# A change to a kernel

A Trainium2 kernel in raw Bass. Each change is traced through the code before it is run; then its result is given, and at the end why.

## The inputs

From the reference program:

~~~python
kernel_name = 'mk_xattn_seq_d4_seqx_r8_57d083'
~~~

The reference program's inputs, by name, type and shape:

~~~text
x: float32 [4, 256, 256]
ctx_2048: float32 [4, 256, 256]
mask_BxS2_bf1: bool [4, 256]
mask_Bx1xSxS2_ff0: float32 [4, 1, 256, 256]
L0_xattn_ln1_scale: float32 [256]
L0_xattn_ln1_offset: float32 [256]
L0_xattn_wq1: float32 [256, 2048]
L0_xattn_bq1: float32 [2048]
L0_xattn_wk1: float32 [256, 2048]
L0_xattn_bk1: float32 [2048]
L0_xattn_wv1: float32 [256, 2048]
L0_xattn_bv1: float32 [2048]
L0_xattn_wo1: float32 [2048, 256]
L0_xattn_bo1: float32 [256]
L0_xattn_bias_k1: float32 [1, 1, 16, 128]
L0_xattn_bias_v1: float32 [1, 1, 16, 128]
L0_xattn_ln2_scale: float32 [256]
L0_xattn_ln2_offset: float32 [256]
L0_xattn_wq2: float32 [256, 2048]
L0_xattn_bq2: float32 [2048]
L0_xattn_wk2: float32 [256, 2048]
L0_xattn_bk2: float32 [2048]
L0_xattn_wv2: float32 [256, 2048]
L0_xattn_bv2: float32 [2048]
L0_xattn_wo2: float32 [2048, 256]
L0_xattn_bo2: float32 [256]
L0_xattn_bias_k2: float32 [1, 1, 16, 128]
L0_xattn_bias_v2: float32 [1, 1, 16, 128]
L0_xattn_ln_mlp_scale: float32 [256]
L0_xattn_ln_mlp_offset: float32 [256]
L0_xattn_w_fc1: float32 [256, 1024]
L0_xattn_b_fc1: float32 [1024]
L0_xattn_w_fc2: float32 [1024, 256]
L0_xattn_b_fc2: float32 [256]
L1_xattn_ln1_w: float32 [256]
L1_xattn_ln1_b: float32 [256]
L1_xattn_ln2_w: float32 [256]
L1_xattn_ln2_b: float32 [256]
L1_xattn_maa_x: float32 [256]
L1_xattn_maa_w1: float32 [256, 160]
L1_xattn_maa_w2: float32 [5, 32, 256]
L1_xattn_maa_stack: float32 [5, 256]
L1_xattn_time_decay: float32 [256]
L1_xattn_decay_w1: float32 [256, 64]
L1_xattn_decay_w2: float32 [64, 256]
L1_xattn_faaaa: float32 [32, 8]
L1_xattn_Wr: float32 [256, 256]
L1_xattn_Wk: float32 [256, 256]
L1_xattn_Wv: float32 [256, 256]
L1_xattn_Wg: float32 [256, 256]
L1_xattn_Wo: float32 [256, 256]
L1_xattn_gn_w: float32 [256]
L1_xattn_gn_b: float32 [256]
L1_xattn_ffn_maa_k: float32 [256]
L1_xattn_ffn_maa_r: float32 [256]
L1_xattn_ffn_Wk: float32 [256, 256]
L1_xattn_ffn_Wr: float32 [256, 256]
L1_xattn_ffn_Wv: float32 [256, 256]
L2_xattn_Wq: float32 [256, 256]
L2_xattn_Wk: float32 [256, 256]
L2_xattn_Wv: float32 [256, 256]
L2_xattn_Wo: float32 [256, 256]
L2_xattn_ln_gamma: float32 [256]
L2_xattn_ln_beta: float32 [256]
L2_xattn_gate: float32 [1]
L3_xattn_Wq: float32 [256, 256]
L3_xattn_bq: float32 [256]
L3_xattn_Wk: float32 [256, 64]
L3_xattn_bk: float32 [64]
L3_xattn_Wv: float32 [256, 64]
L3_xattn_bv: float32 [64]
L3_xattn_Wo: float32 [256, 256]
L3_xattn_bo: float32 [256]
L3_xattn_gamma: float32 [256]
L3_xattn_beta: float32 [256]
~~~

## The kernel

This version passes the check below. Parts that the changes do not touch are left out, as marked.

~~~python
from contextlib import ExitStack
import numpy as np
import concourse.bass as bass
from concourse import mybir
F32 = mybir.dt.float32
F32R = mybir.dt.float32r
U8 = mybir.dt.uint8
ALU = mybir.AluOpType
ACT = mybir.ActivationFunctionType
AX = mybir.AxisListType
P = 128
B, S, D = 4, 256, 256
TOK = B * S
NT = TOK // P
NC = D // P
# ... lines 16 to 34 left out
class Chip:
    def __init__(self, nc, stack):
        self.nc = nc
        def sb(name, shape, dt=F32):
            return stack.enter_context(nc.sbuf_tensor(name, shape, dt))
# ... lines 40 to 46 left out
        self.psum = stack.enter_context(nc.psum_tensor("psum", [P, 8, BANK], F32))
        self.semaphores = []
    def semaphore(self, name):
# ... lines 50 to 56 left out
    def vec(self, name, c, i=0):
        r = VROWS[name] + i
        return self.vecs[:, c, r:r + 1]
def tiles_of(dram):
    return dram.rearrange("b (u p) d -> p (b u) d", p=P)
class LayerNorm:
    def __init__(self, chip, stack, tag, rows, scale_of, offset_of, eps, hi=None, lo=None, plain=None, bank=0, room=None):
        sb = lambda n, s: stack.enter_context(chip.nc.sbuf_tensor(f"{tag}_{n}", s, F32))
        self.tag, self.chip, self.rows, self.scale_of, self.offset_of, self.eps = tag, chip, rows, scale_of, offset_of, float(eps)
        self.hi, self.lo, self.plain, self.bank, self.ready = hi, lo, plain, bank, None
        self.xn, self.full = room if room else (sb("normed", [P, NT, D]), sb("full", [P, 4, BANK]) if hi is not None else None)
        self.bn, self.mv, self.ve, self.rstd = sb("bn", [P, NT, 6]), sb("mean_var", [P, NT, 2]), sb("var_eps", [P, NT]), sb("rstd", [P, NT])
        self.stats, self.aggr, self.var_ok, self.rstd_ok, self.normed, self.turned, self.full_ok, self.hi_ok, self.turned_out = (
            chip.semaphore(f"{tag}_{n}") for n in ("stats", "aggr", "var_ok", "rstd_ok", "normed", "turned", "full_ok", "hi_ok", "turned_out"))
    def piece(self, t, n):
        return t[:, n % 2, (n // 2) * HALF:(n // 2 + 1) * HALF]
    def gpsimd(self, pool):
        for h in range(2):
            four = slice(4 * h, 4 * h + 4)
            pool.wait_ge(self.var_ok, h + 1)
            pool.tensor_tensor(self.rstd[:, four], self.ve[:, four], self.chip.expo[:, four], ALU.pow).then_inc(self.rstd_ok, 1)
        if self.hi is not None:
            for n in (0, 2):
                pool.wait_ge(self.hi_ok, n + 1)
                pool.tensor_tensor(self.piece(self.lo, n), self.full[:, n, :], self.piece(self.hi, n).bitcast(F32), ALU.subtract)
    def statistics(self, dve, h):
        if self.ready:
            dve.wait_ge(self.ready[0], self.ready[1] + 2 * h + 2)
        for j in range(4 * h, 4 * h + 4):
            dve.bn_stats(self.bn[:, j, :], self.rows[:, j, :]).then_inc(self.stats, 1)
        for j in range(4 * h, 4 * h + 4):
            dve.wait_ge(self.stats, j + 1)
            dve.bn_aggr(self.mv[:, j, :], self.bn[:, j, :]).then_inc(self.aggr, 1)
        dve.wait_ge(self.aggr, 4 * h + 4)
        dve.tensor_scalar(self.ve[:, 4 * h:4 * h + 4], self.mv[:, 4 * h:4 * h + 4, 1], self.eps, None, ALU.add).then_inc(self.var_ok, 1)
    def normalise(self, dve, h):
        dve.wait_ge(self.rstd_ok, h + 1)
        for j in range(4 * h, 4 * h + 4):
            dve.tensor_scalar(self.xn[:, j, :], self.rows[:, j, :], self.mv[:, j, 0:1], self.rstd[:, j:j + 1], ALU.subtract, ALU.mult).then_inc(self.normed, 1)
# ... lines 96 to 102 left out
    def tensor(self, pe):
        for n in range(4):
            half, c = n // 2, n % 2
            pe.wait_ge(self.normed, half * 4 + 4)
            for t in range(4):
                mm = pe.transpose(self.chip.psum[:, self.bank + n, t * P:(t + 1) * P], self.xn[:, half * 4 + t, c * P:(c + 1) * P], self.chip.ident[:, :])
            mm.then_inc(self.turned, 1)
    def scalar(self, act):
        for n in range(4):
            half, c = n // 2, n % 2
            src = self.chip.psum[:, self.bank + n, :]
            act.wait_ge(self.turned, n + 1)
            if self.hi is not None:
                act.activation(self.full[:, n, :], src, ACT.Identity, scale=self.scale_of(c), bias=self.offset_of(c)).then_inc(self.full_ok, 1)
            else:
                act.activation(self.plain(c, half), src.rearrange("p (b s) -> p b s", b=2), ACT.Identity, scale=self.scale_of(c), bias=self.offset_of(c)).then_inc(self.turned_out, 1)
def run_layernorm(chip, ln, prefetch=None, turns=(), vector_then=None, scalar_then=None):
    ps = chip.psum
    t_full, t_read = chip.semaphore(f"{ln.tag}_also_turned"), chip.semaphore(f"{ln.tag}_also_read")
    jobs = [(rows, out, n) for rows, out in turns for n in range(4)]
    bank = lambda k: ps[:, (4 + k) % 8, :]
    with chip.nc.Block() as block:
        if prefetch:
            block.sync(prefetch)
        block.gpsimd(ln.gpsimd)
        @block.tensor
        def _(pe):
            for k, (rows, _out, n) in enumerate(jobs):
                for t in range(4):
                    mm = pe.transpose(bank(k)[:, t * P:(t + 1) * P], rows[:, (n % 2) * 4 + t, (n // 2) * P:(n // 2 + 1) * P], chip.ident[:, :])
                mm.then_inc(t_full, 1)
            if jobs:
                pe.wait_ge(t_read, len(jobs))
            ln.tensor(pe)
        @block.scalar
        def _(act):
            for k, (_rows, out, n) in enumerate(jobs):
                act.wait_ge(t_full, k + 1)
                act.activation(out[:, n // 2, (n % 2) * HALF:(n % 2 + 1) * HALF], bank(k), ACT.Copy).then_inc(t_read, 1)
            ln.scalar(act)
            if scalar_then:
                scalar_then(act)
        @block.vector
        def _(dve):
            ln.statistics(dve, 0)
            ln.statistics(dve, 1)
            ln.normalise(dve, 0)
            ln.normalise(dve, 1)
            ln.cut(dve)
            if vector_then:
                vector_then(dve)
QUAD = 4
NQ = H0 // QUAD
HB = B // 2
HT = HALF // P
# ... lines 158 to 189 left out
def stage_layer0(chip, d, raw, prefetch):
    nc, ps = chip.nc, chip.psum
# ... lines 192 to 205 left out
    with ExitStack() as st:
        sb = lambda n, s, t=F32: st.enter_context(nc.sbuf_tensor(f"a_{n}", s, t))
        sem = lambda n: chip.semaphore(f"a_{n}")
# ... lines 209 to 220 left out
        one = sb("ones", [P, 2])
# ... lines 222 to 227 left out
        bn, mv, ve, rstd = sb("ln_bn", [P, HT, 6]), sb("ln_mean_var", [P, HT, 2]), sb("ln_var_eps", [P, HT]), sb("ln_rstd", [P, HT])
# ... lines 229 to 251 left out
        two = lambda ap: ap.rearrange("p (b s) -> p b s", b=HB)
        def later(order, what, steps):
# ... lines 254 to 264 left out
        with nc.Block() as block:
            @block.sync
            def _(sp):
                def weights(n, j):
# ... lines 269 to 281 left out
                    dst = raw[n][:, :, :]
                    if j == LOOPS and n == 'v':
                        dst = dst.rearrange("p c (f n) -> p (c f) n", n=D)
# ... lines 285 to 385 left out
            def _(pe):
# ... lines 387 to 403 left out
                for i in range(-1, LOOPS + 1):
                    for s in ORDER[i]:
# ... lines 406 to 410 left out
                        if k == 'C':
                            half = i + 1
# ... lines 413 to 514 left out
            def _(act):
# ... lines 516 to 524 left out
                for i in range(-1, LOOPS + 1):
                    for s in act_order(ORDER[i]):
                        k, m = s[0], int(s[1])
                        n = USE.get((i, s))
                        if k == 'E':
# ... lines 530 to 533 left out
                            for q in range(2):
                                act.activation(prob[:, m % 4, q, 0:S + 1], s_bank(g)[:, q, 0:S + 1], ACT.Exp,
                                               bias=negm[:, m % 4, q:q + 1], accum_out=tot[:, m % 4, q:q + 1]).then_inc(s_exp, 1)
# ... lines 537 to 574 left out
            def _(dve):
# ... lines 576 to 612 left out
                for i in range(-1, LOOPS + 1):
                    e = event_of(i)
                    t0 = e % 2 * HT
                    for s in dve_order(ORDER[i]):
# ... lines 617 to 665 left out
                        elif k in 'QK':
# ... lines 667 to 671 left out
                            else:
                                dve.scalar_tensor_tensor(k_lo[:, m, :, 0:S], two(acc(n)), hv(att_of(i + 1), 1)[:, hh:hh + 1], k_hi[:, m, :, 0:S].bitcast(F32),
                                                         ALU.add, ALU.subtract).then_inc(acc_free, 1)
                                if m == QUAD - 1:
                                    key_columns(i + 1)
                        elif k == 'V':
                            dve.wait_ge(acc_hi, HI[i, s] + 1)
                            dve.tensor_tensor(v_lo[:, m, :], acc(n), v_hi[:, m, :].bitcast(F32), ALU.subtract).then_inc(acc_free, 1)
                        elif k == 'A':
                            hh = head(i, m)
                            dve.wait_ge(acc_hi, HI[i, s] + 1)
                            dve.scalar_tensor_tensor(c_lo[:, m, :], acc(n), hv(att_of(i), 4)[:, hh:hh + 1], c_hi[:, m, :].bitcast(F32),
                                                     ALU.add, ALU.subtract).then_inc(acc_free, 1)
# ... lines 685 to 687 left out
                        elif k == 'B':
# ... lines 689 to 697 left out
                            dve.tensor_tensor(bvo[0:H0, a, :], bvo[0:H0, a, :], acc(n)[0:H0, 0:D], ALU.add).then_inc(acc_free, 1)
                        elif k == 'O':
                            rows = slice(half_of(i - 1) * HT + 2 * m, half_of(i - 1) * HT + 2 * m + 2)
                            dve.wait_ge(acc_full, n + 1)
                            dve.tensor_tensor(chip.x[:, rows, :], chip.x[:, rows, :], acc(n).rearrange("p (j n) -> p j n", j=2), ALU.add).then_inc(acc_free, 1)
                        elif k == 'F':
                            j = m + (8 if i == LOOPS else 0)
                            dst = [u_of(a, c, m) for a, c in ((q_hi, k_hi), (q_lo, k_lo))]
                            dve.wait_ge(acc_hi, HI[i, s] + 1)
                            dve.tensor_copy(dst[0], two(u[:, j % UB, :])).then_inc(acc_free, 1)
                            dve.wait_ge(acc_free, n + 1)
                            dve.tensor_tensor(dst[1], two(u[:, j % UB, :]), dst[0].bitcast(F32), ALU.subtract).then_inc(u_ok, 1)
                        elif k == 'G':
                            half = m // 2
                            rows = slice(half * HT + 2 * (m % 2), half * HT + 2 * (m % 2) + 2)
                            dve.wait_ge(acc_full, n + 1)
                            dve.wait_ge(b2_ok, half + 1)
                            dve.tensor_tensor(chip.x[:, rows, :], chip.x[:, rows, :], acc(n).rearrange("p (j n) -> p j n", j=2), ALU.add).then_inc(acc_free, 1)
E1 = 256
H1, S1 = 32, 8
KM = 32
NMIX = 5
KD = 64
L1_WEIGHTS = ['Wr', 'Wk', 'Wv', 'Wg', 'Wo', 'ffn_Wk', 'ffn_Wr', 'ffn_Wv']
R1 = S + 1
def layer1_memory(chip, st, d, raw):
    nc = chip.nc
    sb = lambda n, s: st.enter_context(nc.sbuf_tensor(f"r_{n}", s, F32))
    place = [raw[n][:, :, i * E1:(i + 1) * E1] for n in 'qkv' for i in range(2)] + [raw['o'][:, 2 * i:2 * i + 2, :] for i in range(2)]
    w = dict(zip(L1_WEIGHTS, place))
    m = {'w': w, 'maa_w1': sb("maa_w1", [P, NC, NMIX * KM]), 'maa_w2': sb("maa_w2", [P, E1]), 'maa_w2e': sb("maa_w2e", [KM, E1]),
         'decay_w1': sb("decay_w1", [P, NC, KD]), 'decay_w2': sb("decay_w2", [KD, E1]),
         's0': sb("s0", [P, NC, B, S1]), 'ld': chip.semaphore("ld_layer1")}
    ld = m['ld']
    count = [0]
    def load(sp):
        def go(dst, src):
            sp.dma_start(dst, src).then_inc(ld, 16)
            count[0] += 16
        for b in range(B):
            go(m['s0'][:, :, b, :], d['ctx_2048'][b, 2:2 + S1, :].rearrange("r (q e) -> (r q) e", e=S1).rearrange("(c p) e -> p c e", p=P))
        go(m['maa_w1'][:, :, :], d['L1_xattn_maa_w1'].rearrange("(c p) n -> p c n", p=P))
        go(m['maa_w2'][:, :], d['L1_xattn_maa_w2'][0:4].rearrange("i k n -> (i k) n"))
        go(m['maa_w2e'][:, :], d['L1_xattn_maa_w2'][4])
        go(m['decay_w1'][:, :, :], d['L1_xattn_decay_w1'].rearrange("(c p) n -> p c n", p=P))
        go(m['decay_w2'][:, :], d['L1_xattn_decay_w2'])
        for n in L1_WEIGHTS:
# ... lines 745 to 751 stand in the diff
    with ExitStack() as st:
        sb = lambda n, s, t=F32: st.enter_context(nc.sbuf_tensor(f"mix_{n}", s, t))
        sem = lambda n: chip.semaphore(f"mix_{n}")
        sx = sb("shift", [P, NC, B, S])
        first = sb("first", [P, NC, B, S])
        lowA, lowB = sb("lowA", [P, TOK]), sb("lowB", [KM, TOK])
        scaled = sb("scaled", [P, 2, NC, TOK])
        mixed = sb("mixed", [P, 3, NC, TOK])
        e1 = sb("e1", [P, 2, BANK])
        th = sb("th", [P, 2, BANK])
        same = sb("same_head", [P, P])
        dmask = sb("d_mask", [P, S1])
        spread = sb("spread", [P, S1, P], F32R)
        gather = sb("gather", [P, S1, P])
# ... lines 766 to 772 stand in the diff
        ruk, ru = first, mixed[:, 0]
        z = [mixed[:, 2], sx[:, :, :, :].rearrange("p c b s -> p c (b s)")]
        att, sq = scaled[:, 0], scaled[:, 1]
        dec = flat(first[0:KD, 0, :, :])
# ... lines 777 to 785 stand in the diff
        issue = [key for u in uses if u[0] not in turn.values() for key in [u[:2]] + ([(turn[u[0]], u[1])] if u[0] in turn else [])]
        made = {key: i + 1 for i, key in enumerate(issue)}
        nth = lambda i: sum(u[2] == uses[i][2] for u in uses[:i + 1])
        last_read = lambda i: made[('d1', 1) if ORDER[i - 3] == 'w' else ('p' + ORDER[i - 3], 3)]
# ... lines 790 to 804 stand in the diff
        bh = lambda n: slice(2 * (n % 2), 2 * (n % 2) + 2)
        kv_of = lambda c: ps[:, 2 * c:2 * c + 2, :].rearrange("p h n -> p (h n)")
        cm_first, cm_shifted, cm_mixed, k_full, relu_ok, kk_ok, r_full, tanh_ok, o2_full, t_ok = (
            chip.semaphore(f"cm_{n}") for n in ("first", "shifted", "mixed", "k_full", "relu_ok", "kk_ok", "r_full", "tanh_ok", "v_full", "t_ok"))
        sx2, xr = wT, first
        xk = rT[:, :, :].rearrange("p c (b s) -> p c b s", s=S)
        kk = state[:, 0].rearrange("p c b s -> p c (b s)")
        tanh_r = state[:, 1].rearrange("p c b s -> p (c b s)").rearrange("p (t n) -> p t n", n=D)
        gated_v = scaled[:, 0].rearrange("p c n -> p (c n)").rearrange("p (t n) -> p t n", n=D)
        two = lambda q: slice(2 * q, 2 * q + 2)
        def channel_mix_vector(dve):
            def mix(dst, name, h):
                for c in range(NC):
                    dve.wait_ge(cm_shifted, 2 * h + c + 1)
                    dve.scalar_tensor_tensor(dst[:, c, two(h), :], sx2[:, c, two(h), :], chip.vec(name, c), xe[:, c, two(h), 1:R1], ALU.mult, ALU.add).then_inc(cm_mixed, 1)
            def square(c, h):
                dve.wait_ge(relu_ok, 2 * h + c + 1)
                n = 2 * c + h
                dve.scalar_tensor_tensor(kk[:, c, half(n)], ps[:, n, :], 0.0, kk[:, c, half(n)], ALU.max, ALU.mult).then_inc(kk_ok, 1)
            dve.wait_ge(cm_first, 1)
            for h in range(2):
                dve.wait_ge(ln.turned_out, 2 * h + 2)
                for c in range(NC):
                    dve.tensor_tensor(sx2[:, c, two(h), :], xe[:, c, two(h), 0:S], xe[:, c, two(h), 1:R1], ALU.subtract).then_inc(cm_shifted, 1)
# ... lines 829 to 835 left out
            for q in range(4):
                dve.wait_ge(o2_full, q + 1)
                dve.wait_ge(tanh_ok, q + 1)
                dve.scalar_tensor_tensor(gated_v[:, two(q), :], tanh_r[:, two(q), :], 1.0, ps[:, 2 * (q % 2) + q // 2, :].rearrange("p (j n) -> p j n", j=2), ALU.add, ALU.mult).then_inc(t_ok, 1)
                dve.wait_ge(t_ok, q + 1)
                dve.scalar_tensor_tensor(chip.x[:, two(q), :], gated_v[:, two(q), :], 0.5, chip.x[:, two(q), :], ALU.mult, ALU.add)
        def channel_mix_scalar(act):
            for h in range(2):
                for c in range(NC):
                    n = 2 * c + h
                    act.wait_ge(k_full, 2 * h + c + 1)
                    act.activation(kk[:, c, half(n)], ps[:, n, :], ACT.Relu).then_inc(relu_ok, 1)
                for q in (2 * h, 2 * h + 1):
                    act.wait_ge(r_full, q + 1)
                    act.activation(tanh_r[:, two(q), :], ps[:, 4 + q, :].rearrange("p (j n) -> p j n", j=2), ACT.Tanh, scale=0.5).then_inc(tanh_ok, 1)
        def channel_mix_tensor(pe):
            for h in range(2):
                pe.wait_ge(cm_mixed, 4 * h + 2)
                for c in range(NC):
                    n = 2 * c + h
                    for k in range(NC):
                        mm = pe.matmul(ps[:, n, :], w['ffn_Wk'][:, k, c * P:(c + 1) * P], flat(xk[:, k, two(h), :]), start=k == 0, stop=k == NC - 1)
                    mm.then_inc(k_full, 1)
                pe.wait_ge(cm_mixed, 4 * h + 4)
                pe.wait_ge(ln.turned_out, 4)
                for t in range(4 * h, 4 * h + 4):
                    for k in range(NC):
                        mm = pe.matmul(ps[:, 4 + t // 2, (t % 2) * D:(t % 2 + 1) * D], xr[:, k, t // 2, (t % 2) * P:(t % 2 + 1) * P], w['ffn_Wr'][:, k, :], start=k == 0, stop=k == NC - 1)
                    if t % 2:
                        mm.then_inc(r_full, 1)
            for t in range(NT):
                q = t // 2
                if t % 4 == 0:
                    pe.wait_ge(kk_ok, 2 * (t // 4) + 2)
                for k in range(NC):
                    mm = pe.matmul(ps[:, 2 * (q % 2) + q // 2, (t % 2) * D:(t % 2 + 1) * D], kk[:, k, t * P:(t + 1) * P], w['ffn_Wv'][:, k, :], start=k == 0, stop=k == NC - 1)
# ... lines 872 to 877 stand in the diff
                    n, bank = num[key], bank_of(key)
                    prior = [i for i in range(n) if bank_of(uses[i][:2]) == bank]
                    if prior:
                        pe.wait_ge(act_free if uses[prior[-1]][2] == 'act' else dve_free, nth(prior[-1]))
                    return ps[:, bank, :]
                def product(key, weight, cols, src, rows=P):
                    out = begin(key)[0:rows, :]
                    for c in range(NC):
                        mm = pe.matmul(out, weight[:, c, cols], src(c), start=c == 0, stop=c == NC - 1)
                    mm.then_inc(full, 1)
                def spread_values(e, c):
                    if c == 0:
# ... lines 890 to 904 stand in the diff
                    if key == ('pg', 0):
# ... lines 906 to 918 stand in the diff
                        else:
                            lhs, rhs = m['maa_w2e'][:, c * P:(c + 1) * P], lowB[:, half(n)]
                        tile = (KM * i, 0) if i < 4 else (0, 0)
                        pe.matmul(out, lhs, rhs, start=True, stop=True, tile_position=tile).then_inc(full, 1)
                    elif what == 'd1':
                        if n == 0:
                            pe.wait_ge(mix_dve, 1)
                            pe.wait_ge(mix_pool, 1)
                        product(key, m['decay_w1'], slice(0, KD), lambda c: mixed[:, 0, c, half(n)], KD)
                    elif what == 'd2':
                        pe.wait_ge(dec_ok, 2)
                        out = begin(key)
                        pe.matmul(out, m['decay_w2'][:, (n // 2) * P:(n // 2 + 1) * P], dec[:, half(n)], start=True, stop=True).then_inc(full, 1)
                    else:
# ... lines 933 to 936 left out
                        product(key, w['W' + what[1]], slice((n // 2) * P, (n // 2 + 1) * P), lambda c: mixed[:, i % 3, c, half(n)])
                def gather_outputs(g, cs):
                    for c in cs:
                        pe.wait_ge(z_ok, NC * g + c + 1)
                        for n in (2 * c, 2 * c + 1):
                            mm = pe.matmul(ps[:, 4 + n, :], gather[:, g, :], z[g % 2][:, c, half(n)], start=g == 0, stop=g == S1 - 1)
                            if g == S1 - 1:
                                mm.then_inc(g_full, 1)
                    if g < S1 - 1 and 1 in cs:
                        mm.then_inc(g_full, 1)
                def gather_bonus(n):
                    if n == 0:
                        pe.wait_ge(centre_ok, 1)
                    pe.wait_ge(ru_v, n // 2 + 1)
                    pe.matmul(ps[:, 4 + n, :], centre[:, :], att[:, n // 2, half(n)], start=False, stop=False)
                for e in range(2, S1):
                    spread_values(e, 0)
                    if e == S1 - 1:
                        gather_outputs(e - LATE, range(NC))
# ... lines 956 to 962 stand in the diff
                        pe.wait_ge(ru_read, 4)
                    if e < S1 - 1:
                        gather_outputs(e - LATE, range(NC))
                    if e >= 5:
                        gather_bonus(e - 5)
                gather_bonus(3)
                gather_outputs(S1 - 2, range(NC))
                gather_outputs(S1 - 1, range(NC))
                for n in range(4):
                    pe.wait_ge(sq_ok, n + 1)
                    pe.matmul(ps[:, n, :], same[:, :], sq[:, n // 2, half(n)], start=True, stop=True).then_inc(var_full, 1)
                for t in range(NT):
# ... lines 975 to 977 left out
                        if t == 0:
                            pe.wait_ge(log_ok, 4)
                    for c in range(NC):
                        mm = pe.matmul(ps[:, t // 2, (t % 2) * D:(t % 2 + 1) * D], z[0][:, c, t * P:(t + 1) * P], w['Wo'][:, c, :], start=c == 0, stop=c == NC - 1)
                    if t % 2:
                        mm.then_inc(o_full, 1)
                ln.tensor(pe)
# ... lines 985 to 997 stand in the diff
                for e in range(S1):
                    dve.tensor_scalar(spread[:, e, :], same[:, :], dmask[:, e:e + 1], None, ALU.mult).then_inc(spread_ok, 1)
                dve.scalar_tensor_tensor(centre[:, :], same[:, :], -1.0 / S1, chip.ident[:, :], ALU.mult, ALU.add).then_inc(centre_ok, 1)
                for e in range(S1):
                    dve.tensor_scalar(gather[:, e, :], same[:, :], -1.0 / S1, None, ALU.mult).then_inc(gather_low, 1)
                for e in range(S1):
                    dve.wait_ge(gather_low, e + 1)
                    dve.tensor_scalar(gather[:, e, e:P:S1], same[:, e:P:S1], 1.0 - 1.0 / S1, None, ALU.mult).then_inc(gather_ok, 1)
                def scale(i, x, n):
                    c, h = ch(n)
                    dve.wait_ge(full, made['m' + x, n])
                    dve.scalar_tensor_tensor(batches(scaled[:, i % 2, c, half(n)]), batches(ps[:, bank_of(('m' + x, n)), :]),
                                             chip.vec('L1_xattn_maa_stack', c, MIX[x]), sx[:, c, bh(n), :], ALU.add, ALU.mult).then_inc(dve_free, 1)
                def values_low(c):
                    dve.wait_ge(v_hi_ok, c + 1)
                    dve.tensor_tensor(v_lo[:, c, :, 0:R1], vT[:, c, :, :], v_hi[:, c, :, 0:R1].bitcast(F32), ALU.subtract).then_inc(v_lo_ok, 1)
                for i, x in enumerate(ORDER):
# ... lines 1015 to 1035 stand in the diff
                        if (e, c) == LAST:
                            dve.wait_ge(g_full, S1 - 2)
# ... lines 1038 to 1048 stand in the diff
                    dve.scalar_tensor_tensor(att[:, n // 2, half(n)], ps[:, 4 + n, :], chip.vec('L1_xattn_gn_w', n // 2), sq[:, n // 2, half(n)], ALU.mult, ALU.mult).then_inc(gn_ok, 1)
# ... lines 1050 to 1055 stand in the diff
                    norm(i)
                    if i:
                        gate(i - 1)
                gate(3)
                dve.tensor_copy(xe[:, :, :, 0:1], chip.vecs[:, :, PREV:PREV + B].unsqueeze(3)).then_inc(cm_first, 1)
                for q in range(4):
                    dve.wait_ge(o_full, q + 1)
                    dve.scalar_tensor_tensor(chip.x[:, 2 * q:2 * q + 2, :], ps[:, q, :].rearrange("p (j n) -> p j n", j=2), 0.5,
                                             chip.x[:, 2 * q:2 * q + 2, :], ALU.mult, ALU.add).then_inc(x_ok, 1)
                    if q % 2:
                        ln.statistics(dve, q // 2)
                for h in range(2):
                    ln.normalise(dve, h)
                channel_mix_vector(dve)
            @block.gpsimd
            def _(pool):
# ... lines 1072 to 1078 stand in the diff
                pool.wait_ge(mats, 2)
                pool.affine_select(out=v, in_=v, compare_op=ALU.is_ge, fill=0.0, base=S1 - 1, pattern=[[S1, HP], [0, S1]], channel_multiplier=-1).then_inc(mats, 1)
                for i, x in enumerate(ORDER):
                    pool.wait_ge(dve_free, nth(num[('m' + x, 3)]))
                    if i >= 3:
                        pool.wait_ge(full, last_read(i))
                    pool.tensor_tensor(batches(mixed[:, i % 3, 1, :]), batches(scaled[:, i % 2, 1, :]), cur(1), ALU.add).then_inc(mix_pool, 1)
                pool.wait_ge(act_free, nth(num['pr', 3]))
                for e in range(S1):
                    if e >= 2:
                        pool.wait_ge(g_full, e - 1)
                    for c in range(NC):
                        if (e, c) == LAST:
                            continue
                        pool.wait_ge(st_ok, e * NC + c + 1)
                        pool.tensor_tensor(z[e % 2][:, c, :], rT[:, c, :], flat(state[:, e % 2, c, :, :]), ALU.mult).then_inc(z_ok, 1)
                    if e == 0:
# ... lines 1096 to 1101 stand in the diff
                        pool.tensor_tensor(batches(att[:, c, :]), batches(ru[:, c, :]), vT[:, c, :, 1:R1], ALU.mult).then_inc(ru_v, 1)
# ... lines 1103 to 1121 stand in the diff
                            act.wait_ge(act_free, nth(i))
                            act.sem_inc(dec_ok, 2)
                    elif what == 'd2':
                        act.activation(e1[:, n % 2, :], src, ACT.Exp, bias=chip.vec('L1_xattn_time_decay', c)).then_inc(act_free, 1)
                        act.wait_ge(act_free, nth(i))
                        act.activation(wT[:, c, bh(n), 1:S], batches(e1[:, n % 2, :])[:, :, 0:S - 1], ACT.Exp, scale=-1.0).then_inc(e_ok, 1)
                        act.wait_ge(e_ok, n + 1)
                    elif what in ('pk', 'pv'):
                        act.activation((kT if what == 'pk' else vT)[:, c, bh(n), 1:R1], batches(src), ACT.Copy).then_inc(act_free, 1)
                        if what == 'pv' and h == 1:
                            act.wait_ge(act_free, nth(i))
                            act.wait_ge(mats_zero, 3)
                            act.activation(v_hi[:, c, :, 0:R1], vT[:, c, :, :], ACT.Copy).then_inc(v_hi_ok, 1)
                    elif what == 'pr':
# ... lines 1136 to 1144 stand in the diff
                for i, n in enumerate(SEQ):
                    act.wait_ge(var_full, n + 1)
                    act.activation(sq[:, n // 2, half(n)], ps[:, n, :], ACT.Ln, scale=1.0 / S1, bias=epsc[:, :]).then_inc(log_ok, 1)
                for i, n in enumerate(SEQ):
                    act.wait_ge(log_ok, i + 1)
                    act.activation(sq[:, n // 2, half(n)], sq[:, n // 2, half(n)], ACT.Exp, scale=-0.5).then_inc(rstd_ok, 1)
                ln.scalar(act)
# ... lines 1152 to 1180 left out
def last_layers_orders():
# ... lines 1182 to 1213 left out
    bank, earlier, held, ring = {}, {}, {}, 0
# ... lines 1215 to 1267 left out
def layers_2_and_3(chip, d, out):
    nc, ps = chip.nc, chip.psum
    pe_order, act_order, dve_order, bank_of, earlier, behind = last_layers_orders()
# ... lines 1271 to 1278 left out
    with ExitStack() as st:
        sb = lambda n, s, t=F32: st.enter_context(nc.sbuf_tensor(n, s, t))
        sem = lambda n: chip.semaphore(f"t_{n}")
# ... lines 1282 to 1294 left out
        bn, mv, ve, rstd = sb("fin_bn", [P, NT, 6]), sb("fin_mean_var", [P, NT, 2]), sb("fin_var_eps", [P, NT]), sb("fin_rstd", [P, NT])
# ... lines 1296 to 1309 left out
        f_full, act_free, dve_free, hi_ok = sem("piece_full"), sem("piece_read_act"), sem("piece_read_dve"), sem("hi_ok")
        s_full, s_read, shifted, act_shifted, turned, exp_ok, a_done, kept = (
            sem(n) for n in ("scores_full", "scores_read", "shifted", "shifted_act", "turned", "exp_ok", "sums_done", "sums_kept"))
        zeroed, placed, scaled, ones, bo_ok, mask_ok, mask_steps, gate_ok, inv_ok, bias_ok = (
            sem(n) for n in ("zeroed", "placed", "scaled", "ones", "bo_ok", "mask_ok", "mask_steps", "gate_ok", "inv_ok", "bias_ok"))
        stats, aggr, var_ok, rstd_ok, y_ok, z_ok, o_ok, stored = (
            sem(f"fin_{n}") for n in ("stats", "aggr", "var_ok", "rstd_ok", "y_ok", "z_ok", "o_ok", "stored"))
        ln = LayerNorm(chip, st, "ln_ctx", chip.ctx, lambda c: chip.vec('L2_xattn_ln_gamma', c), lambda c: chip.vec('L2_xattn_ln_beta', c),
                       EPS0, room=(pT[:, 0:4, :].rearrange("p k (u n) -> p (k u) n", u=2), None))
# ... lines 1319 to 1342 left out
        with nc.Block() as block:
# ... lines 1344 to 1365 left out
            def _(pe):
# ... lines 1367 to 1380 left out
                def piece(p):
                    kind, bank = p[0], ps[:, bank_of['F', p], :]
# ... lines 1383 to 1504 left out
            def _(act):
                def evict(p):
# ... lines 1507 to 1520 left out
                    else:
                        _, l, h, c = p
                        r = P if kind == 'Q' else SMALL[l].KR
                        dst = (q_hi if kind == 'Q' else k_hi)[0:r, c, :]
# ... lines 1525 to 1564 left out
            def _(dve):
                inverses = [0]
                def evict(p):
# ... lines 1568 to 1602 left out
                    else:
                        _, l, b = p
                        two = chip.x[:, 2 * b:2 * b + 2, :]
# ... lines 1606 to 1664 left out
            def _(pool):
# ... lines 1666 to 1691 left out
                def add_bias(b):
                    r = ROWS.index('L3_xattn_bo')
                    made(pool, ('XT3', b))
                    two = chip.x[:, 2 * b:2 * b + 2, :]
                    pool.tensor_tensor(two, two, chip.rows[:, r:r + 1, :].to_broadcast([P, 2, D]), ALU.add).then_inc(bo_ok, 1)
                def extras(i):
# ... lines 1698 to 1701 left out
                    if i == 8:
                        pool.wait_ge(ld['q3'], 16)
                        pool.tensor_scalar(w3['q'][:, :, :], w3['q'][:, :, :], -SMALL[3].scale, None, ALU.mult).then_inc(scaled, 1)
                    if i == 10:
                        pool.tensor_scalar(nq[:, :].unsqueeze(2), chip.vecs[:, :, VROWS['L3_xattn_bq']:VROWS['L3_xattn_bq'] + 1], -SMALL[3].scale, None, ALU.mult).then_inc(bias_ok, 1)
                        clear(selq[3][:].rearrange("p a g j r w -> p (a g j r w)").bitcast(F32))
                    for k in range(4):
# ... lines 1709 to 1712 left out
                        if i == 40 + 3 * k:
                            pool.wait_ge(ld['mask3'], 16)
                            two = mask3[:, 2 * k:2 * k + 2, :]
                            pool.tensor_scalar(two, two, -1.0, None, ALU.mult).then_inc(mask_ok, 1)
# ... lines 1717 to 1738 left out
                for i in range(HEADS):
                    if not on_scalar(i):
                        pool.wait_ge(s_read, i + 1)
                        pool.tensor_tensor(sc[:, i % SC, :, :], sc[:, i % SC, :, :],
                                           m[:, i % SC, :].unsqueeze(2).to_broadcast([P, 2, S]), ALU.subtract).then_inc(shifted, 1)
                    extras(i)
                inverse_deviation(B - 1)
def build(nc, d, out):
    with ExitStack() as stack:
        chip = Chip(nc, stack)
        with ExitStack() as l01:
            raw = {n: l01.enter_context(nc.sbuf_tensor(f"w{n}_raw", [P, QUAD, D] if n == 'o' else [P, NC, BANK], F32)) for n in 'qkvo'}
# ... lines 1751 to 1754 left out
            def context_again(sp):
                sp.dma_start(chip.ctx[:, 0:HT, :], tiles_of(d['ctx_2048'])[:, 0:HT, :]).then_inc(ld_ctx, 16)
                sp.wait_ge(ld_ctx, 16)
            with ExitStack() as l1:
                sb = lambda n, s: l1.enter_context(nc.sbuf_tensor(n, s, F32))
                xe = sb("xn_T", [P, NC, B, R1])
                def ln_l1(i):
# ... lines 1762 to 1775 stand in the diff
_DIRECT += [f'L1_xattn_{n}' for n in ('maa_w1', 'maa_w2', 'decay_w1', 'decay_w2')]
_DIRECT += ['mask_BxS2_bf1', 'mask_Bx1xSxS2_ff0', 'L2_xattn_gate', 'L3_xattn_bk', 'L3_xattn_bv'] + [f'L3_xattn_W{n}' for n in 'qkvo']
_TURNED = [f'L1_xattn_{n}' for n in L1_WEIGHTS] + [f'L2_xattn_W{n}' for n in 'qkvo']
def kernel(**inputs):
    import numpy as _np
    import concourse.bacc as _bacc
    from concourse import mybir as _mybir
# ... lines 1783 to 1785 left out
    laid['vecs'] = _np.concatenate([_np.reshape(inputs[n], (-1, D)) for n in VECS]
                                   + [_np.reshape(inputs['ctx_2048'][:, i], (-1, D)) for i in range(2)], 0)
# ... lines 1788 to 1794 left out
    out = nc.dram_tensor("out_0_dram", (B, S, D), F32, kind="ExternalOutput").ap()
# ... lines 1796 to 1798 left out
~~~

## The check

Each version is built for the chip and then run in the instruction-level simulator with its race detector on. The run must end, and the outputs must be finite and agree with the reference within bounds. A version can fail by a data race, a semaphore race, a deadlock, NaN or inf, wrong values, a read of memory that it has not written, or a refusal by the build. The simulator fills memory that was never written with NaN and refuses most reads of bytes that still belong to an earlier tile. The race detector takes semaphore waits and drains, with what follows from them, as order. Queue order serves between TensorE's matmuls and transposes, except in the row-tile case below; on another engine it does not order a compute instruction's write after an earlier compute instruction's read, whatever the distance. It also counts as data races, when nothing orders them, two engines on one PSUM bank and 32-partition quadrant, reads included; two matmuls from different row tiles of one tiling mode into one bank and quadrant; and two Pool instructions in which different Q7 cores both read or both write the same 16 partitions, the cores being counted from each operand's start partition. A wait on an engine's compute instruction covers its earlier compute instructions. Most reads of SBUF or PSUM bytes last written under another tensor's name are refused, padding included.

## Change 1, to the kernel above

~~~diff
--- before.py
+++ after.py
@@ -745,7 +745,7 @@
             go(w[n][:, :, :], d[f'L1_xattn_{n}_T'].rearrange("(c p) n -> p c n", p=P))
         sp.wait_ge(ld, count[0])
     return m, load
-def stage_rwkv(chip, m, xe, kT, vT, rT, wT, gT, make_ln):
+def stage_layer1(chip, m, xe, kT, vT, rT, wT, gT, make_ln, prefetch):
     nc, ps = chip.nc, chip.psum
     w = m['w']
     HP = P // S1
@@ -766,7 +766,7 @@
         centre = sb("centre", [P, P])
         v_hi, v_lo = sb("v_hi", [P, NC, B, R1 + 1], F32R), sb("v_lo", [P, NC, B, R1 + 1], F32R)
         state = sb("state", [P, 2, NC, B, S])
-        epsc = sb("eps", [P, 1])
+        epsc, one = sb("eps", [P, 1]), sb("one", [P, 1])
         cur = lambda c: xe[:, c, :, 1:R1]
         flat = lambda ap: ap.rearrange("p b s -> p (b s)")
         batches = lambda ap: ap.rearrange("p (b s) -> p b s", s=S)
@@ -777,9 +777,9 @@
         tanh_of = lambda n: (th if n < 2 else e1)[:, n % 2, :]
         MIX = {'w': 1, 'k': 0, 'v': 2, 'r': 3, 'g': 4}
         ORDER = 'wkvrg'
-        BANKS = {'low': (0, 1, 2, 3), 'mw': (4, 5, 6, 7), 'mk': (0, 1, 2, 3), 'd1': (4, 5), 'mv': (6, 7, 0, 1), 'mr': (2, 3, 4, 5),
-                 'pk': (6, 7, 0, 1), 'd2': (2, 3, 4, 5), 'pv': (6, 7, 4, 5), 'mg': (6, 7, 4, 5), 'pr': (6, 7, 4, 5), 'pg': (6, 7, 4, 5)}
-        uses = [(what, n, 'dve' if what[0] == 'm' or what == 'pg' else 'act') for what in BANKS for n in range(len(BANKS[what]))]
+        BANKS = {'low': (0, 1), 'mw': (4, 5, 6, 7), 'mk': (0, 1, 2, 3), 'logate': (4, 5), 'd1': (6, 7), 'mv': (4, 5, 0, 1), 'mr': (2, 3, 6, 7),
+                 'pk': (4, 5, 0, 1), 'd2': (2, 3, 6, 7), 'mg': (0, 1, 4, 5), 'pv': (6, 7, 2, 3), 'pr': (4, 5, 6, 7), 'pg': (4, 5, 6, 7)}
+        uses = [(what, n, 'dve' if what[0] == 'm' else 'act') for what in BANKS for n in range(len(BANKS[what]))]
         num = {u[:2]: i for i, u in enumerate(uses)}
         bank_of = lambda key: BANKS[key[0]][key[1]]
         turn = {'mw': 'mk', 'mv': 'mr'}
@@ -790,15 +790,16 @@
         full, act_free, dve_free, shifted, first_ok, low_ok, mix_dve, mix_pool, dec_ok, e_ok, th_ok = (
             sem(n) for n in ("full", "act_read", "dve_read", "shifted", "first_ok", "low_ok", "mixed_dve",
                              "mixed_pool", "dec_ok", "e_ok", "th_ok"))
-        (mats, dmask_ok, spread_ok, gather_ok, gather_low, centre_ok, mats_zero, v_hi_ok, v_lo_ok, uk_ok, ruk_ok, v_full, kv_ok, s0_ok, st_ok, z_ok, g_full, ru_full, ru_v, att_ok,
+        (mats, dmask_ok, spread_ok, gather_ok, gather_low, centre_ok, ones_ok, th_more, gate_ok, mats_zero, v_hi_ok, v_lo_ok, uk_ok, ruk_ok, v_full, kv_ok, s0_ok, st_ok, z_ok, g_full, ru_full, ru_v, att_ok,
          sq_ok, var_full, log_ok, rstd_ok, gn_ok, gated, o_full, ru_read, x_ok) = (
-            sem(n) for n in ("mats", "dmask_ok", "spread_ok", "gather_ok", "gather_low", "centre_ok", "first_zero", "v_hi_ok", "v_lo_ok", "uk_ok", "ruk_ok", "v_full", "kv_ok", "s0_ok",
+            sem(n) for n in ("mats", "dmask_ok", "spread_ok", "gather_ok", "gather_low", "centre_ok", "ones_ok", "th_more", "gate_ok", "first_zero", "v_hi_ok", "v_lo_ok", "uk_ok", "ruk_ok", "v_full", "kv_ok", "s0_ok",
                              "states_ok", "z_ok", "gathered", "ru_full", "ru_v", "gn_read", "squared", "var_full",
                              "log_ok", "rstd_ok", "normed", "gated", "out_full", "ru_read", "x_ok"))
         LATE = 2
         LAST = (S1 - 1, NC - 1)
         SEQ = (0, 2, 1, 3)
-        ln = make_ln(st, bank=4, room=(mixed[:, 1].rearrange("p c (t n) -> p (c t) n", n=D), None))
+        room = (mixed[:, 1].rearrange("p c (t n) -> p (c t) n", n=D), None)
+        ln1, ln = make_ln(1)(st, bank=4, room=room), make_ln(2)(st, bank=4, room=room)
         ln.ready = (x_ok, 0)
         ch = lambda n: (n // 2, n % 2)
         half = lambda n: slice((n % 2) * HALF, (n % 2 + 1) * HALF)
@@ -872,6 +873,7 @@
                 if t % 2:
                     mm.then_inc(o2_full, 1)
         with nc.Block() as block:
+            block.sync(prefetch)
             @block.tensor
             def _(pe):
                 def begin(key):
@@ -890,15 +892,21 @@
                         pe.wait_ge(spread_ok, e + 1)
                     if e == 0:
                         pe.wait_ge(v_lo_ok, c + 1)
-                        pe.wait_ge(act_free, nth(num['d2', 1]))
+                        if c == 0:
+                            pe.wait_ge(dve_free, nth(num['mg', 1]))
+                        else:
+                            pe.wait_ge(act_free, nth(num['pv', 3]))
                     else:
                         pe.wait_ge(st_ok, (e - 1) * NC + c + 1)
                     for n in (2 * c, 2 * c + 1):
                         out = batches(ps[:, n, :])
                         pe.matmul(out, spread[:, e, :], v_hi[:, c, bh(n), 0:S], start=True, stop=False)
                         pe.matmul(out, spread[:, e, :], v_lo[:, c, bh(n), 0:S], start=False, stop=True).then_inc(v_full, 1)
+                ln1.tensor(pe)
                 for key in issue:
                     what, n = key
+                    if key == ('mw', 0):
+                        pe.wait_ge(ln1.turned_out, 4)
                     if key == ('pr', 0):
                         spread_values(0, 0)
                         spread_values(0, 1)
@@ -906,13 +914,16 @@
                         spread_values(1, 0)
                     if key == ('pg', 2):
                         spread_values(1, 1)
-                    if what == 'low':
-                        pe.wait_ge(first_ok, 2)
+                    if what in ('low', 'logate'):
+                        pe.wait_ge(first_ok, NC * n + NC)
                         src = lambda c: flat(first[:, c, bh(n), :])
-                        product(key, m['maa_w1'], slice(0, P) if n < 2 else slice(P, NMIX * KM), src, P if n < 2 else KM)
+                        if what == 'low':
+                            product(key, m['maa_w1'], slice(0, P), src)
+                        else:
+                            product(key, m['maa_w1'], slice(P, NMIX * KM), src, KM)
                     elif what[0] == 'm':
                         i, (c, _h) = MIX[what[1]], ch(n)
-                        pe.wait_ge(low_ok, 4)
+                        pe.wait_ge(low_ok, 4 if i == 4 else 2)
                         out = begin(key)
                         if i < 4:
                             lhs, rhs = m['maa_w2'][KM * i:KM * i + KM, c * P:(c + 1) * P], lowA[KM * i:KM * i + KM, half(n)]
@@ -956,7 +967,7 @@
                     spread_values(e, 1)
                     if e == 2:
                         pe.wait_ge(ruk_ok, NC)
-                        pe.wait_ge(dve_free, nth(num['pg', 3]))
+                        pe.wait_ge(act_free, nth(num['pg', 3]))
                         for n in range(4):
                             pe.matmul(ps[:, 4 + n, :], same[:, :], flat(ruk[:, n // 2, bh(n), :]), start=True, stop=True).then_inc(ru_full, 1)
                         pe.wait_ge(gather_ok, S1)
@@ -985,13 +996,19 @@
                 channel_mix_tensor(pe)
             @block.vector
             def _(dve):
+                for h in range(2):
+                    ln1.statistics(dve, h)
+                for h in range(2):
+                    ln1.normalise(dve, h)
                 dve.tensor_copy(xe[:, :, :, 0:1], chip.vecs[:, :, PREV + B:PREV + 2 * B].unsqueeze(3)).then_inc(shifted, 1)
                 dve.wait_ge(shifted, 1)
-                for c in range(NC):
-                    dve.tensor_tensor(sx[:, c, :, :], xe[:, c, :, 0:S], cur(c), ALU.subtract).then_inc(shifted, 1)
-                for c in range(NC):
-                    dve.wait_ge(shifted, c + 2)
-                    dve.scalar_tensor_tensor(first[:, c, :, :], sx[:, c, :, :], chip.vec('L1_xattn_maa_x', c), cur(c), ALU.mult, ALU.add).then_inc(first_ok, 1)
+                for h in range(2):
+                    for c in range(NC):
+                        dve.wait_ge(ln1.turned_out, NC * h + c + 1)
+                        dve.tensor_tensor(sx[:, c, two(h), :], xe[:, c, two(h), 0:S], xe[:, c, two(h), 1:R1], ALU.subtract).then_inc(shifted, 1)
+                    for c in range(NC):
+                        dve.wait_ge(shifted, NC * h + c + 2)
+                        dve.scalar_tensor_tensor(first[:, c, two(h), :], sx[:, c, two(h), :], chip.vec('L1_xattn_maa_x', c), xe[:, c, two(h), 1:R1], ALU.mult, ALU.add).then_inc(first_ok, 1)
                 dve.tensor_reduce(dmask[:, :], chip.ident[:, :].rearrange("p (h e) -> p e h", e=S1), AX.X, ALU.add).then_inc(dmask_ok, 1)
                 dve.wait_ge(mats, 3)
                 dve.wait_ge(dmask_ok, 1)
@@ -1015,21 +1032,19 @@
                     if i >= 2:
                         dve.wait_ge(mix_pool, i - 1)
                     for n in range(4):
-                        if x == 'g' and n % 2 == 0:
-                            values_low(n // 2)
                         scale(i, x, n)
                     dve.wait_ge(dve_free, nth(num[('m' + x, 3)]))
                     if i >= 3:
                         dve.wait_ge(full, last_read(i))
                     dve.tensor_tensor(batches(mixed[:, i % 3, 0, :]), batches(scaled[:, i % 2, 0, :]), cur(0), ALU.add).then_inc(mix_dve, 1)
+                for c in range(NC):
+                    values_low(c)
                 for e in range(S1):
                     for c in range(NC):
-                        for n in (2 * c, 2 * c + 1):
-                            dve.wait_ge(v_full, 4 * e + n + 1)
-                            dve.tensor_tensor(batches(ps[:, n, :]), kT[:, c, bh(n), 0:S], batches(ps[:, n, :]), ALU.mult).then_inc(kv_ok, 1)
-                        dve.wait_ge(kv_ok, 4 * e + 2 * c + 2)
-                        dve.tensor_copy(batches(kv_of(c))[:, :, 0:1], m['s0'][:, c, :, e:e + 1]).then_inc(s0_ok, 1)
                         dve.wait_ge(s0_ok, e * NC + c + 1)
+                        later = batches(kv_of(c))[:, :, 1:S]
+                        dve.tensor_tensor(later, kT[:, c, :, 1:S], later, ALU.mult).then_inc(kv_ok, 1)
+                        dve.wait_ge(kv_ok, e * NC + c + 1)
                         if e >= 2:
                             dve.wait_ge(z_ok, (e - 2) * NC + c + 1)
                         dve.tensor_tensor_scan(flat(state[:, e % 2, c, :, :]), flat(wT[:, c, :, :]), kv_of(c), 0.0, ALU.mult, ALU.add).then_inc(st_ok, 1)
@@ -1038,11 +1053,6 @@
                             dve.wait_ge(st_ok, S1 * NC)
                             dve.wait_ge(z_ok, S1 * NC - 1)
                             dve.tensor_tensor(z[e % 2][:, c, :], rT[:, c, :], flat(state[:, e % 2, c, :, :]), ALU.mult).then_inc(z_ok, 1)
-                    if e == 1:
-                        for n in range(4):
-                            c, h = ch(n)
-                            dve.wait_ge(th_ok, n + 1)
-                            dve.scalar_tensor_tensor(gT[:, c, half(n)], tanh_of(n), 1.0, ps[:, bank_of(('pg', n)), :], ALU.add, ALU.mult).then_inc(dve_free, 1)
                 def norm(i):
                     n = SEQ[i]
                     dve.wait_ge(rstd_ok, i + 1)
@@ -1050,6 +1060,7 @@
                 def gate(i):
                     n = SEQ[i]
                     dve.wait_ge(gn_ok, i + 1)
+                    dve.wait_ge(gate_ok, 4)
                     dve.scalar_tensor_tensor(z[0][:, n // 2, half(n)], att[:, n // 2, half(n)], chip.vec('L1_xattn_gn_b', n // 2), gT[:, n // 2, half(n)],
                                              ALU.add, ALU.mult).then_inc(gated, 1)
                 for i in range(4):
@@ -1072,7 +1083,9 @@
                 for t in (kT, vT, wT):
                     pool.memset(t[:, :, :, 0:1], 0.0).then_inc(mats_zero, 1)
                 pool.memset(epsc[:, :], EPS0)
+                pool.memset(one[:, :], 1.0).then_inc(ones_ok, 1)
                 pool.memset(same[:, :], 1.0).then_inc(mats, 1)
+                ln1.gpsimd(pool)
                 v = same[:, :].rearrange("p (h e) -> p h e", e=S1)
                 pool.wait_ge(mats, 1)
                 pool.affine_select(out=v, in_=v, compare_op=ALU.is_ge, fill=0.0, base=0, pattern=[[-S1, HP], [0, S1]], channel_multiplier=1).then_inc(mats, 1)
@@ -1096,6 +1109,11 @@
                         for c in range(NC):
                             pool.wait_ge(uk_ok, c + 1)
                             pool.tensor_tensor(flat(ruk[:, c, :, :]), rT[:, c, :], flat(ruk[:, c, :, :]), ALU.mult).then_inc(ruk_ok, 1)
+                    if e in (2, 5):
+                        for n in (0, 1) if e == 2 else (2, 3):
+                            pool.wait_ge(th_more, n + 1)
+                            pool.wait_ge(act_free, nth(num['pg', n]))
+                            pool.tensor_tensor(gT[:, n // 2, half(n)], tanh_of(n), gT[:, n // 2, half(n)], ALU.mult).then_inc(gate_ok, 1)
                     if e in (3, 4):
                         c = e - 3
                         pool.wait_ge(ru_read, 4)
@@ -1103,19 +1121,32 @@
                 ln.gpsimd(pool)
             @block.scalar
             def _(act):
+                def first_states(e, c):
+                    act.wait_ge(v_full, 4 * e + 2 * c + 2)
+                    act.activation(batches(kv_of(c))[:, :, 0:1], m['s0'][:, c, :, e:e + 1], ACT.Copy).then_inc(s0_ok, 1)
+                ln1.scalar(act)
+                act.wait_ge(ones_ok, 1)
                 for i, (what, n, reader) in enumerate(uses):
                     c, h = ch(n)
                     src = ps[:, bank_of((what, n)), :]
-                    if reader == 'act' or what == 'pg':
+                    if what == 'pr' and n == 0:
+                        first_states(0, 0)
+                        first_states(0, 1)
+                    if what == 'pg' and n % 2 == 0:
+                        first_states(1, n // 2)
+                    if reader == 'act':
                         act.wait_ge(full, made[what, n])
                     if what == 'pg':
                         act.activation(tanh_of(n), src, ACT.Tanh, scale=0.5).then_inc(th_ok, 1)
-                    elif what == 'low':
-                        dst, src = (lowA[:, half(n)], src) if n < 2 else (lowB[:, half(n)], src[0:KM, :])
+                        act.activation(gT[:, c, half(n)], src, ACT.Copy).then_inc(act_free, 1)
+                        act.wait_ge(th_ok, n + 1)
+                        act.activation(tanh_of(n), tanh_of(n), ACT.Identity, bias=one[:, :]).then_inc(th_more, 1)
+                    elif what in ('low', 'logate'):
+                        dst, src = (lowA[:, half(n)], src) if what == 'low' else (lowB[:, half(n)], src[0:KM, :])
                         act.activation(dst, src, ACT.Tanh).then_inc(act_free, 1)
-                        if n == 3:
+                        if n == 1:
                             act.wait_ge(act_free, nth(i))
-                            act.sem_inc(low_ok, 4)
+                            act.sem_inc(low_ok, 2)
                     elif what == 'd1':
                         act.activation(dec[:, half(n)], src[0:KD, :], ACT.Tanh).then_inc(act_free, 1)
                         if n == 1:
@@ -1136,9 +1167,13 @@
                         act.activation(rT[:, c, half(n)], src, ACT.Copy).then_inc(act_free, 1)
                         if h == 1:
                             act.activation(ruk[:, c, :, :], kT[:, c, :, 1:R1], ACT.Identity, scale=chip.vec('L1_xattn_faaaa', c)).then_inc(uk_ok, 1)
-                for n in range(4):
-                    act.wait_ge(ru_full, n + 1)
-                    act.activation(ru[:, n // 2, half(n)], ps[:, 4 + n, :], ACT.Copy).then_inc(ru_read, 1)
+                for e in range(2, S1):
+                    for c in range(NC):
+                        first_states(e, c)
+                    if e == 2:
+                        for n in range(4):
+                            act.wait_ge(ru_full, n + 1)
+                            act.activation(ru[:, n // 2, half(n)], ps[:, 4 + n, :], ACT.Copy).then_inc(ru_read, 1)
                 for n in range(4):
                     act.wait_ge(g_full, S1 + n)
                     act.activation(sq[:, n // 2, half(n)], ps[:, 4 + n, :], ACT.Square).then_inc(sq_ok, 1)
@@ -1762,14 +1797,12 @@
                     return lambda stack, **place: LayerNorm(chip, stack, f"ln_r{i}", chip.x, lambda c: chip.vec(f'L1_xattn_ln{i}_w', c),
                                                             lambda c: chip.vec(f'L1_xattn_ln{i}_b', c), EPS0,
                                                             plain=lambda c, half: xe[:, c, 2 * half:2 * half + 2, 1:R1], **place)
-                with ExitStack() as st:
-                    run_layernorm(chip, ln_l1(1)(st), context_again)
                 with ExitStack() as seq:
                     sq = lambda n, s: seq.enter_context(nc.sbuf_tensor(n, s, F32))
                     kT, vT = sq("k_T", [P, NC, B, R1]), sq("v_T", [P, NC, B, R1])
                     wT = sq("w_T", [P, NC, B, S])
                     rT, gT = sq("r_T", [P, NC, TOK]), sq("g_T", [P, NC, TOK])
-                    stage_rwkv(chip, m, xe, kT, vT, rT, wT, gT, ln_l1(2))
+                    stage_layer1(chip, m, xe, kT, vT, rT, wT, gT, ln_l1, context_again)
         chip.renew_semaphores()
         layers_2_and_3(chip, d, out)
 _DIRECT = ['x', 'ctx_2048'] + [f'L0_xattn_w{n}{a}' for a in (1, 2) for n in 'qkvo'] + ['L0_xattn_w_fc1', 'L0_xattn_w_fc2']
~~~

### Trace

1. The diff in order.
   - `stage_rwkv` becomes `stage_layer1`, with `prefetch`.
   - A `one` [P,1] tile is added.
   - BANKS is redrawn: `low` has two entries, `logate` is new, and `pg` becomes an ACT use.
   - Semaphores `ones_ok`, `th_more` and `gate_ok` are added. `ln1` and `ln` share a room in `mixed[:, 1]`.
   - PE: `ln1.tensor`, new waits in `spread_values`, `low`/`logate` and `mw`.
   - DVE: ln1 work, `sx`/`first` by halves, `values_low` moved, `s0` copy and gate product removed.
   - Pool: `one`, `ln1.gpsimd`, gate product into `gT`.
   - ACT: `first_states`, `ln1.scalar`, tanh plus one, `ru` reads moved.
   - The separate ln1 block goes.

2. Names and space. `one`, `room`, `later` and `two` (`slice(2*q, 2*q+2)`) are defined before use. `make_ln(1)(st, ...)` matches the `ln_l1` lambda. `ln1` with a room adds bn 192, mean_var 64, var_eps 32 and rstd 32, so 320 bytes, plus 4 for `one`. The full total cannot be formed, because some Chip tiles are left out. Three semaphores come and run_layernorm's two go for this stage, so one is added net.

3. ln1 to `first`. Can DVE read `xe` before ACT writes it? `ln1.scalar` increments `turned_out` to 2*half+c+1, and DVE waits `NC * h + c + 1`: 1, 2, then 3, 4. Column 0 is covered by `shifted` 1. The `sx` writes raise `shifted` to 2, 3 and then 4, 5, and the reads wait `NC * h + c + 2`, the same numbers. `low` n waits `first_ok` 2 or 4, matching `bh(n)`. Pool's `cur(1)` read follows `dve_free`, after DVE's wait for 4. Closed.

4. The shared room. `ln1.xn` is `mixed[:, 1]`, next written by the i=1 mix. DVE waits `full` of `mw`/`mk` first, and PE issues those after the ln1 transposes and `wait_ge(ln1.turned_out, 4)`; Pool waits `dve_free` of `mk` 3. No overlap remains.

5. Banks, by issue: low0, low1, mw0, mk0 … mk3, logate, d1, mv/mr, pk, d2, mg, pv, pr, pg. `begin` takes the last earlier use on the bank.
   - mw0 (4) has no earlier use, but ln1's banks 4..7 are covered by `turned_out` 4.
   - mk0 (0) waits low0. logate0 (4) waits mw0. d1 0 (6) waits mw2.
   - mv0 (4) waits logate0, mv2 (0) waits mk0. mr0 (2) waits mk2, mr2 (6) waits d1 0.
   - pk0 waits mv0; d2 0 waits mr0; mg0 (0) waits pk2; mg2 (4) waits pk0.
   - pv0 (6) waits d2 2; pv2 (2) waits d2 0; pr0 (4) waits mg2; pr2 (6) waits pv0; pg0 waits pr0.
   The Trainium skill's PSUM page says row tiles sharing a bank need ordering by software; here each reuse follows the reader's release, which follows the earlier matmul.

6. Counts. ACT visits low 1-2, logate 3-4, d1 5-6, pk 7-10, d2 11-14, pv 15-18, pr 19-22, pg 23-26, each raising `act_free` once; for `pg` the Copy does it, after the tanh read. DVE visits mw, mk, mv, mr, mg, the order of `uses`. `sem_inc(low_ok, 2)` gives 2 after `low` and 4 after `logate`; only i == 4 waits for 4. These agree.

7. First trips of the state loop. `spread_values(0,0)` writes banks 0, 1 after `dve_free` of mg1, the last use there; (0,1) writes 2, 3 after `act_free` of pv3, the last there. `v_full` becomes 4. `first_states(0,0)` waits 2, writes column 0 of the four batches, and raises `s0_ok` to 1. Could ACT and DVE meet in a bank? DVE touches banks 2c, 2c+1 only after `s0_ok` e*2+c+1, multiplies columns 1..255, waits `kv_ok` e*2+c+1, then scans. PE rewrites that pair after `st_ok`, and ACT returns after `v_full` 4e+2c+2. The cycle is closed at every edge.

8. Does it deadlock? PE at pr0 waits `v_lo_ok`, which needs DVE past mg and ACT past pv; both matmul groups were issued earlier. DVE's mg mix waits `full` of pk3, also earlier. At pg0 PE waits `st_ok` 1, needing `s0_ok` 1, which ACT gives at pr0. ACT at pg0 waits `v_full` 6, from `spread_values(1,0)` just before. At pg2 PE waits `st_ok` 2 and ACT waits 8. At e=2 ACT waits 10 and 12, then `ru_full`; PE issues both spreads, then the `ru` matmuls. Nothing ACT awaits lies behind `ru_read`. At e=7 `gather_outputs(5)` precedes `spread_values(7,1)`; ACT's (7,0) wait of 30 is already issued, and its wait of 32 depends on z up to 5 and `st_ok` 14. It ends.

9. The gate. ACT writes tanh, copies src to `gT`, waits `th_ok` n+1, and adds one through `bias=one`, after `ones_ok`. `e1` for n = 2, 3 was read by d2, closed by `act.wait_ge(e_ok, n + 1)`. Pool waits `th_more` and `act_free`, multiplies SBUF only, and raises `gate_ok` to 2 at e=2 and to 4 at e=5. DVE's `gate` waits 4. The value (tanh+1)*p is unchanged. The `ru` matmuls reuse banks 4..7 after `act_free` of pg3, which covers the tanh reads.

10. Aliases. `dec` is inside `first`: ACT's d1 write waits `full` of d1, after logate on PE. `ruk` follows pr, after d2. `z[1]` is `sx`: Pool waited `dve_free` of mg3. `z[0]` is `mixed[:, 2]`, read last by pv, before `act_free` of pr3. DVE's rewrite of `scaled` at i=3 follows its wait on `dve_free` of mv3, which covers the i=1 mix. `chip.ctx` is not touched by any printed line of this stage, so the moved prefetch meets nobody.

11. Weighing. No fault was found. The riskiest new access is ACT's column-0 write into the live `kv` banks; `act.wait_ge(v_full, 4 * e + 2 * c + 2)` and DVE's `s0_ok` wait close it. What remains is SBUF room that cannot be totalled and unseen lines. The forecast is a pass.

Verdict before the run: it passes the check (chance of passing: 84 in 100).

### Result

The version passed the check. It also gave the right result on a Trainium2 chip.

## Why change 1 passed

A near version failed with a data race:

~~~text
PsumBankConflict: PSUM bank conflict (core 0): DVE READ(psum) and the earlier Activation WRITE(psum) both use PSUM bank 0, partitions 0-31, and nothing orders them: the earlier instruction is Activation instruction #722 and engine DVE is only synchronized with Activation instructions through #721.
Prior Instruction I-10630 : ACT Activation wait:S[mix_v_full]>=2 out=[dt.float32@psum_set:[[4096, 128], [256, 4]]] in=[dt.float32@r_s0_set:[[64, 128], [8, 4]], 0, 1, 0] func=ActivationFunctionType.Copy  update:S[mix_s0_ok]++1
[cut]
~~~

From that version to this one:

~~~diff
--- before.py
+++ after.py
@@ -1042,9 +1042,8 @@
                 for e in range(S1):
                     for c in range(NC):
-                        dve.wait_ge(v_full, 4 * e + 2 * c + 2)
+                        dve.wait_ge(s0_ok, e * NC + c + 1)
                         later = batches(kv_of(c))[:, :, 1:S]
                         dve.tensor_tensor(later, kT[:, c, :, 1:S], later, ALU.mult).then_inc(kv_ok, 1)
                         dve.wait_ge(kv_ok, e * NC + c + 1)
-                        dve.wait_ge(s0_ok, e * NC + c + 1)
                         if e >= 2:
                             dve.wait_ge(z_ok, (e - 2) * NC + c + 1)
~~~

The riskiest place is the state loop. `first_states` on ACT writes column 0 of each batch in the kv banks, while DVE multiplies columns 1 to 255 of each batch in the same banks in place. Disjoint columns do not help: the PSUM page of the Trainium skill counts any two engines on one bank and 32-partition quadrant as a collision.

ACT starts after `act.wait_ge(v_full, 4 * e + 2 * c + 2)`. DVE first executes `dve.wait_ge(s0_ok, e * NC + c + 1)`, a count that only ACT's finished write raises. This also carries the matmul order, because ACT itself waited on `v_full`. DVE then waits `kv_ok` before the scan. PE rewrites a pair only after `st_ok`, and ACT returns only after the next `v_full`.

The near version shows what that position prevents. Its DVE waited `v_full` with ACT's own count, so one matmul released both engines, and the `s0_ok` wait stood after the multiply. The message names ACT's Copy from `r_s0_set`, with `wait:S[mix_v_full]>=2` and `mix_s0_ok`, so e = 0, c = 0, on bank 0. DVE was synchronized only through #721, and the write is #722. The DVE read is likely the first `tensor_tensor`, since the message does not print that instruction.

The trace in hindsight. The forecast was right. Step 7 decided it: it traces `v_full` to `first_states`, then `s0_ok`, `kv_ok` and `st_ok`, and names the pair that the near version's message reports.

Step 8 has false words: "Nothing ACT awaits lies behind `ru_read`". ACT's `first_states(3, 0)` waits `v_full` 14, and PE issues that spread after `pe.wait_ge(ru_read, 4)`. There is still no cycle, because ACT raises `ru_read` to 4 at e = 2, before that wait.

Step 2 left the SBUF total open because of left-out tiles; the pass settles that it fits. Step 10 rested on printed lines only for `chip.ctx`; the pass settles that the prefetch raced nothing.

To carry over. When one engine's write into a PSUM bank is moved beside another engine's in-place work on that bank, check that the second engine waits on the first's completion before its first access, even where the columns are disjoint; a shared wait on the matmul orders neither against the other.
